# A change to a kernel

A Trainium2 kernel in raw Bass. Each change is traced through the code before it is run; then its result is given, and at the end why.

## The inputs

From the reference program:

~~~python
kernel_name = 'mk_cond_resid_d2_seqx_r4_fb6a28'
~~~

The reference program's inputs, by name, type and shape:

~~~text
x: float32 [4, 512, 256]
cond_1024: float32 [4, 256]
L0_cond_w_q: float32 [256, 256]
L0_cond_b_q: float32 [256]
L0_cond_w_k: float32 [256, 256]
L0_cond_b_k: float32 [256]
L0_cond_w_v: float32 [256, 256]
L0_cond_b_v: float32 [256]
L0_cond_w_o: float32 [256, 256]
L0_cond_b_o: float32 [256]
L0_cond_w_f1: float32 [256, 1024]
L0_cond_b_f1: float32 [1024]
L0_cond_w_f2: float32 [1024, 256]
L0_cond_b_f2: float32 [256]
L0_cond_w_ada: float32 [256, 1536]
L0_cond_b_ada: float32 [1536]
L1_cond_Wx: float32 [256, 1024]
L1_cond_Wh: float32 [256, 1024]
L1_cond_b: float32 [1024]
~~~

## The kernel

This version passes the check below. Parts that the changes do not touch are left out, as marked.

~~~python
import math
from contextlib import ExitStack
import numpy as np
import concourse.bass as bass
from concourse import mybir
F32 = mybir.dt.float32
F16 = mybir.dt.float16
I32 = mybir.dt.int32
ALU = mybir.AluOpType
ACT = mybir.ActivationFunctionType
AX = mybir.AxisListType
B, T, D, H, FF, P = 4, 512, 256, 16, 1024, 128
HD = D // H
KD = D // P
KF = FF // P
NB = T // P
NT = B * NB
HP = H // 2
GC = 4 * D // P
EPS, LN_EPS = 1e-7, 1e-6
MAX_TANH = float(np.float32(1.0 - 1e-5))
REACH = float(np.arctanh(np.float64(MAX_TANH)))
# ... lines 23 to 25 left out
TINY = 1e-30
# ... lines 27 to 29 left out
SERIES_BELOW = 0.01
class Chain:
    def __init__(self, eng, sem, held, per_round):
        self.eng, self.sem, self.held, self.per_round, self.base, self.n = eng, sem, held, per_round, 0, 0
    def round(self, number):
        self.base, self.n = (number - 1) * self.per_round, 0
    def link(self, ins):
        self.n += 1
# ... lines 38 to 76 stand in the diff
    ctx = ExitStack()
    with ctx:
        def sb(name, shape, dt=F32):
            return ctx.enter_context(nc.sbuf_tensor(name, shape, dt))
        def sem(name):
            return ctx.enter_context(nc.semaphore(name))
        wo = sb("wo", [P, KD, D])
        wf1 = sb("wf1", [P, KD, FF])
        wf2 = sb("wf2", [P, KF, D])
        wx = sb("wx", [P, KD, 4 * D])
        wh16 = sb("wh16", [P, 2, KD, 4 * D], F16)
        bo = sb("bo", [P, D])
        bf1c = sb("bf1c", [P, KF])
        bf2 = sb("bf2", [P, D])
        blc = sb("blc", [P, GC])
        blc2 = sb("blc2", [P, GC])
        badac = sb("badac", [P, 6 * KD])
        ident = sb("ident", [P, P])
        ident16 = sb("ident16", [P, P], F16)
        ones = sb("ones", [P, P])
        adac = sb("adac", [P, 6 * KD, B])
        rows = sb("rows", [P, 4, D])
        cst = sb("cst", [P, 3, NT])
        big1 = sb("big1", [P, 8])
        sc = sb("sc", [P, NUMBERS])
        unit = sb("unit", [P, GC])
        h0c = sb("h0c", [P, GC, B])
# ... lines 104 to 108 left out
        mv1 = sb("mv1", [P, 2])
# ... lines 110 to 113 left out
        oT = sb("oT", [P, 2, KD, NB, B, RING])
# ... lines 115 to 120 left out
        uo = sb("uo", [P, 2, D])
        osq = sb("osq", [P, D])
        oS = sb("oS", [P, D])
# ... lines 124 to 130 stand in the diff
        wqkv = place[:, 0:1536].rearrange("p (k a d) -> p k a d", k=KD, a=3)
# ... lines 132 to 138 stand in the diff
        xn = sb("xn", [P, D])
        uT = sb("uT", [P, 2, KD, P])
        usq = sb("usq", [P, KD, P])
        wh = oT[:, :, :, :, :, :].rearrange("p a k w b t -> p (a k w b t)").rearrange("p (k n) -> p k n", k=KD)
        v32 = osq[:].rearrange("p (h e) -> p h e", h=H)
# ... lines 144 to 162 left out
        pV, pM, pP = bank[2], bank[3], bank[4]
        def half_words(i):
            return bank[i].bitcast(F16)
        names = """achain ada_s adap c0t c0t_s consts dinit gp gp_s h0_s h0p held hsc
            l_A l_F l_O l_c l_cc l_gA l_gF l_gO l_hi l_hs l_ig l_init l_lo l_oU l_tA l_tC l_tF l_tO l_x0
            ld_b ld_c ld_h ld_w ld_x0 ld_x1 ld_x2 ld_x3 ld_r0 ld_r1 ld_r2 ln1 ln1z lnr o_d0 o_d1 o_s o_T
# ... lines 169 to 175 stand in the diff
            eng.wait_ge(s[name], value)
            eng.sem_inc(s["held"], 1)
        at = {}
        def num(name, w=1):
            if name not in at:
                at[name] = (sum(v[1] for v in at.values()), w)
                assert sum(v[1] for v in at.values()) <= NUMBERS
# ... lines 183 to 188 stand in the diff
            g = nc.gpsimd
            a, b, c = num(f"a{w}", w), num(f"b{w}", w), num(f"c{w}", w)
            nc_, nd = num(f"nc{w}", w), num(f"nd{w}", w)
            ch.link(g.tensor_tensor(a, m, m, ALU.mult))
            ch.link(g.tensor_tensor(b, a, var, ALU.add))
            ch.link(g.tensor_scalar(nsq, b, float(D), None, ALU.mult))
            power(ch, a, nsq, HALF_UP, w)
            ch.link(g.tensor_scalar(nd, a, EPS, None, ALU.max))
            ch.link(g.tensor_scalar(nc_, nd, MAX_TANH, None, ALU.min))
            ch.link(g.tensor_scalar(a, nc_, 1.0, None, ALU.add))
            ch.link(g.tensor_scalar(b, nc_, -1.0, 1.0, ALU.mult, ALU.add))
            power(ch, c, b, DOWN, w)
            g.tensor_tensor(num(f"z{w}", w), a, c, ALU.mult).then_inc(done, 1)
        def to_norm(ch, w, m, var, k_out, km_out, done, km_out_scaled=True):
            g = nc.gpsimd
            a, b, c = num(f"a{w}", w), num(f"b{w}", w), num(f"c{w}", w)
            nc_, nd, lam, L = num(f"nc{w}", w), num(f"nd{w}", w), num(f"lam{w}", w), num(f"L{w}", w)
            n2, ser = num(f"n2{w}", w), num(f"ser{w}", w)
            power(ch, a, nd, DOWN, w)
            ch.link(g.tensor_tensor(b, L, a, ALU.mult))
            ch.link(g.tensor_scalar(lam, b, 0.5, None, ALU.mult))
            ch.link(g.tensor_tensor(n2, nc_, nc_, ALU.mult))
            ch.link(g.tensor_scalar(ser, n2, 1.0 / 9, 1.0 / 7, ALU.mult, ALU.add))
            for term in (1.0 / 5, 1.0 / 3, 1.0):
                ch.link(g.tensor_tensor(a, ser, n2, ALU.mult))
                ch.link(g.tensor_scalar(ser, a, term, None, ALU.add))
            ch.link(g.tensor_scalar(c, n2, SERIES_BELOW, None, ALU.is_lt))
            ch.link(g.tensor_tensor(a, ser, lam, ALU.subtract))
            ch.link(g.tensor_tensor(b, a, c, ALU.mult))
            ch.link(g.tensor_tensor(a, lam, b, ALU.add))
            ch.link(g.tensor_tensor(b, a, a, ALU.mult))
            ch.link(g.tensor_tensor(c, b, var, ALU.mult))
            ch.link(g.tensor_scalar(b, c, LN_EPS, None, ALU.add))
            power(ch, c, b, HALF_DOWN, w)
            ch.link(g.tensor_tensor(b, a, c, ALU.mult))
            ch.link(g.tensor_tensor(a, b, m, ALU.mult))
            ch.link(g.tensor_copy(k_out, b))
            g.tensor_scalar(km_out, a if km_out_scaled else m, -1.0, None, ALU.mult).then_inc(done, 1)
        def clip(ch, dst, nsq, w, a, b, done=None):
            g = nc.gpsimd
            ch.link(g.tensor_scalar(a, nsq, TINY, None, ALU.max))
            power(ch, b, a, HALF_DOWN, w)
            last = g.tensor_scalar(dst, b, REACH, 1.0, ALU.mult, ALU.min)
            if done is None:
# ... lines 233 to 238 stand in the diff
        def gate_cols(which, r):
            bk, g0, n = GATE_BANKS[which]
            return bk[:, r * n * B * 2:(r + 1) * n * B * 2].rearrange("p (c e) -> p c e", e=2)
        WLOADS = 9
        W1 = 2 * HD + 1
        def x_of(n):
# ... lines 245 to 251 stand in the diff
            sp.dma_start(c0, cond).then_inc(s["ld_c"], 16)
            for j in range(NB):
# ... lines 254 to 256 left out
            sp.dma_start(wo[:], w_o.rearrange("(k p) n -> p k n", p=P)).then_inc(s["ld_w"], 16)
            sp.dma_start(wf1[:], w_f1.rearrange("(k p) n -> p k n", p=P)).then_inc(s["ld_w"], 16)
            sp.dma_start(wf2[:], w_f2.rearrange("(k p) n -> p k n", p=P)).then_inc(s["ld_w"], 16)
            sp.dma_start(wx[:], w_x.rearrange("(k p) n -> p k n", p=P)).then_inc(s["ld_w"], 16)
            sp.dma_start(bf1c[:], b_f1.rearrange("(c p) -> p c", p=P), allow_slow_non_contiguous=True).then_inc(s["ld_w"], 16)
            sp.dma_start(blc[:], b_l.rearrange("(c p) -> p c", p=P), allow_slow_non_contiguous=True).then_inc(s["ld_w"], 16)
            def load_rows(n):
                for b in range(B):
                    sp.dma_start(xr[RING * b:RING * (b + 1), n % 3, :], x[b, RING * n:RING * (n + 1), :]).then_inc(s[f"ld_r{n % 3}"], 16)
# ... lines 266 to 277 left out
        def _(pool):
# ... lines 279 to 317 left out
            def merged(k, r):
                F = lambda name: num(name, 2 * H)[:, k % 2 * H:(k % 2 + 1) * H]
                if r == 2:
# ... lines 321 to 324 left out
                    g.tensor_scalar(num("smn", H), num("ssn", H), REACH * REACH, None, ALU.min).then_inc(s["m_mn"], 1)
# ... lines 326 to 328 left out
                    ch.link(g.tensor_tensor(num("fd", H), num("fr", H), F("rd"), ALU.mult))
                if r == 4:
                    hold(pool, "m_now", k + 1)
                    ch.link(g.tensor_scalar(one("nown"), one("now"), 1.0 / (HEAD * HEAD), None, ALU.mult))
                    clip(ch, one("sow"), one("nown"), 1, one("cam"), one("cbm"))
                    ch.link(g.tensor_scalar(num("fe", H), num("fd", H), one("sow"), None, ALU.mult))
# ... lines 335 to 399 stand in the diff
        def _(pe):
            mm, tr = nc.tensor.matmul, nc.tensor.transpose
# ... lines 402 to 413 left out
            tr(bank[6][0:1, 0:P], big1[:, 2:3], ident[:]).then_inc(s["wmax"], 1)
            pe.wait_ge(s["pk"], 2)
            mm(bank[6][:, 256:257], ones[0:1, :], big1[0:1, 4:5], start=True, stop=True).then_inc(s["wmax"], 1)
# ... lines 417 to 468 left out
            def scores(m):
                k, h = m // H, m % H
                j, b, hp, half = k // B, k % B, h // 2, h % 2
# ... lines 472 to 488 left out
            def attention(t):
                if t - 5 in HEAD_AT:
                    weighted(HEAD_AT[t - 5])
                if t in HEAD_AT:
                    scores(HEAD_AT[t])
            def wait_pM(use, n):
# ... lines 495 to 576 stand in the diff
                    cols = gate_cols(which, r)[:, c * B:(c + 1) * B, :]
                    for kc in range(KD):
                        for half in range(2):
                            last = mm(cols, wh16[:, half, kc, (g0 + c) * P:(g0 + c + 1) * P], hl[:, :, kc, :, 2].rearrange("p e b -> p b e"),
                                      start=False, stop=c == w - 1 and kc == KD - 1 and half == 1, skip_group_check=True)
                return last
            def step(i):
# ... lines 584 to 586 left out
                gate_products(0, i % ROUND).then_inc(s["l_A"], 1)
                gate_products(1, i % ROUND).then_inc(s["l_F"], 1)
                gate_products(2, i % ROUND).then_inc(s["l_O"], 1)
            def out_rows(n):
                pe.wait_ge(s["l_hs"], RING * (n + 1))
                wait_pM("out", n)
# ... lines 593 to 613 stand in the diff
                    mm(pF[:, D:2 * D], ident16[:], zeros[:], start=False, stop=False, skip_group_check=True)
            for t in range(FIRST, T):
                if t >= 0:
                    step(t)
                pieces(t, attention, merged, post, out_rows)
# ... lines 619 to 622 left out
        def _(act):
            A = nc.scalar.activation
# ... lines 625 to 627 left out
            for i, bias in enumerate((b_q, b_k, b_v)):
                act.dma_start(bqkv[:, i, :], bias.partition_broadcast(P)).then_inc(s["ld_b"], 16)
            act.dma_start(bo[:], b_o.partition_broadcast(P)).then_inc(s["ld_b"], 16)
            act.dma_start(bf2[:], b_f2.partition_broadcast(P)).then_inc(s["ld_b"], 16)
            for i, part in enumerate((2, 5, 4, 3)):
                act.dma_start(rows[:, i, :], b_ada[part * D:(part + 1) * D].partition_broadcast(P)).then_inc(s["ld_b"], 16)
# ... lines 634 to 636 left out
            def norm_x(k, b, first):
                if not first:
                    act.wait_ge(s["p_xT"], k)
                A(xn[:], xin[:, bass.ds(k, 1), :].rearrange("p o d -> p (o d)") if not first else xin[:, 0, :], ACT.Identity,
                  scale=kap[:, bass.ds(k, 1)] if not first else kap[:, 0:1],
                  bias=kmn[:, bass.ds(k, 1)] if not first else kmn[:, 0:1]).then_inc(s["p_xn"], 1)
                act.wait_ge(s["p_xT"], k + 1)
                for c in range(KD):
                    last = A(uT[:, 0, c, :], bank[0][:, c * P:(c + 1) * P], ACT.Identity,
                             scale=adac[:, KD + c, bass.ds(b, 1)] if not first else adac[:, KD + c, 0:1],
                             bias=adac[:, c, bass.ds(b, 1)] if not first else adac[:, c, 0:1])
# ... lines 648 to 672 left out
            def attention(t):
                if t - 1 in HEAD_AT:
# ... lines 675 to 677 left out
                    A(weights[:, m % 4, 0, :], bank[m % 2], ACT.Exp, scale=1.0 / (math.sqrt(HD) * QK_UP * QK_UP)).then_inc(s["t_e"], 1)
                if t in HEAD_AT:
# ... lines 680 to 683 left out
                    A(w32[:, m % 4, :], bank[m % 2], ACT.Exp, scale=1.0 / (math.sqrt(HD) * QK_UP * QK_UP)).then_inc(s["t_E"], 1)
            def merged(k, r):
                if r == 1:
                    act.wait_ge(s["t_u"], 2 * k + 2)
# ... lines 688 to 769 stand in the diff
                A(tA[:], gA[:], ACT.Tanh, scale=down).then_inc(s["l_tA"], 1)
                act.wait_ge(s["l_gF"], m)
                A(cmul[:, :, 1], gF[:], ACT.Tanh, scale=down).then_inc(s["l_tF"], 1)
                act.wait_ge(s["l_gO"], m)
                A(tO[:], gO[:], ACT.Tanh, scale=down).then_inc(s["l_tO"], 1)
                act.wait_ge(s["l_c"], m)
                A(tC, cnew[:, :, 2], ACT.Tanh, scale=0.5).then_inc(s["l_tC"], 1)
# ... lines 777 to 781 left out
        def _(v):
# ... lines 783 to 806 left out
            def link(ins):
                nonlocal nv
                nv += 1
                ins.then_inc(s["vchain"], 1)
                v.wait_ge(s["vchain"], nv)
# ... lines 812 to 910 left out
            def attention(t):
# ... lines 912 to 915 left out
                if m % 8 == 7:
                    k, at_ = m // H, m % H // 8 * 8
# ... lines 918 to 922 left out
                    d.reciprocal(num("rd", 2 * H)[:, k % 2 * H + at_:k % 2 * H + at_ + 8], two[:, :, HD]).then_inc(s["t_rd"], 1)
                    halves = bass.AP(two.tensor, two.offset, [two.ap[0], [W1, 8], [1, HD], [HD + 1, 2]])
                    d.tensor_reduce(uo[:, k % 2, at_ * HD:(at_ + 8) * HD].rearrange("p (h e) -> p h e", e=HD), halves,
                                    axis=AX.X, op=ALU.add).then_inc(s["t_u"], 1)
            def merged(k, r):
                by_head = lambda t: t.rearrange("p (h e) -> p h e", e=HD)
                if r == 2:
# ... lines 930 to 932 left out
                    d.tensor_reduce(num("ssh", H), by_head(osq[:]), axis=AX.X, op=ALU.add).then_inc(s["m_ss"], 1)
                if r == 4:
                    v.wait_ge(s["m_mn"], k + 1)
                    d.tensor_reduce(one("now"), num("smn", H), axis=AX.X, op=ALU.add).then_inc(s["m_now"], 1)
                if r == 7:
                    v.wait_ge(s["m_F"], k + 1)
                    if k >= 1:
                        v.wait_ge(s["m_oT"], k)
# ... lines 941 to 966 stand in the diff
                    v.wait_ge(s["n_km"], n + 1)
# ... lines 968 to 994 stand in the diff
                v.wait_ge(s["l_A"], m)
                d.tensor_reduce(gA[:], gate_cols(0, i % ROUND), axis=AX.X, op=ALU.add).then_inc(s["l_gA"], 1)
                v.wait_ge(s["l_F"], m)
                d.tensor_reduce(gF[:], gate_cols(1, i % ROUND), axis=AX.X, op=ALU.add).then_inc(s["l_gF"], 1)
                v.wait_ge(s["l_O"], m)
                d.tensor_reduce(gO[:], gate_cols(2, i % ROUND), axis=AX.X, op=ALU.add).then_inc(s["l_gO"], 1)
                v.wait_ge(s["l_tA"], m)
                d.scalar_tensor_tensor(cadd[:, :, 2], tA[:, 0:8], 1.0, tA[:, 8:16], ALU.add, ALU.mult).then_inc(s["l_ig"], 1)
                v.wait_ge(s["l_ig"], m)
                v.wait_ge(s["l_tF"], m)
                d.tensor_tensor_scan(cnew[:].rearrange("p c e -> p (c e)"), cmul[:].rearrange("p c e -> p (c e)"),
                                     cadd[:].rearrange("p c e -> p (c e)"), 0.0, ALU.mult, ALU.add).then_inc(s["l_c"], 1)
                v.wait_ge(s["l_tO"], m)
                d.tensor_scalar(oU, tO[:], 1.0, 0.5 * H_UP, ALU.add, ALU.mult).then_inc(s["l_oU"], 1)
# ... lines 1009 to 1013 left out
                d.tensor_tensor_scan(lo3, ot3[:].rearrange("p c e -> p (c e)"), hi3, 0.0, ALU.mult, ALU.subtract).then_inc(s["l_lo"], 1)
                d.tensor_copy(cadd[:, :, 0:2], cnew[:, :, 2:3].to_broadcast([P, KD * B, 2])).then_inc(s["l_cc"], 1)
                n = i // RING
                d.tensor_tensor(hs[:, n % 2, :, :, i % RING], by_k(oU), by_k(tC), ALU.mult).then_inc(s["l_hs"], 1)
            def out_rows(n):
# ... lines 1019 to 1021 left out
                d.scalar_tensor_tensor(ot[n % 2], pM[:, 0:D], 1.0 / H_UP, X_of(n), ALU.mult, ALU.add).then_inc(s["o_s"], 1)
            v.wait_ge(s["p_kT"], NT + 1)
# ... lines 1024 to 1032 stand in the diff
            out_rows(NT - 1)
_INS = ["x", "cond_1024"] + [f"L0_cond_{n}" for n in ("w_q", "b_q", "w_k", "b_k", "w_v", "b_v", "w_o", "b_o", "w_f1", "b_f1",
                                                        "w_f2", "b_f2", "w_ada", "b_ada")] + ["L1_cond_Wx", "L1_cond_Wh", "L1_cond_b"]
# ... lines 1036 to 1050 left out
~~~

## The check

Each version is built for the chip and then run in the instruction-level simulator with its race detector on. The run must end, and the outputs must be finite and agree with the reference within bounds. A version can fail by a data race, a semaphore race, a deadlock, NaN or inf, wrong values, a read of memory that it has not written, or a refusal by the build. The simulator fills memory that was never written with NaN and refuses most reads of bytes that still belong to an earlier tile.

## Change 1, to the kernel above

~~~diff
--- before.py
+++ after.py
@@ -38,39 +38,48 @@
         ins.then_inc(self.sem, 1)
         self.eng.wait_ge(self.sem, self.base + self.n)
         self.eng.sem_inc(self.held, 1)
+    def send(self, ins):
+        self.n += 1
+        ins.then_inc(self.sem, 1)
     def full(self):
         assert self.n == self.per_round, (self.n, self.per_round)
 NUMBERS = 800
-FIRST = -126
-PAUSE = 48
+FIRST = -147
+PAUSE = 65
+ROW_TILE = 64
+SETTLE = 12
 HEADS = B * NB * H
 RING = 32
 ROUND = 16
 LN2 = math.log(2.0)
-LIGHT, HEAVY, EARLY = 3000, 3600, 1300
+WF1_AT = (26, 27, 28, 29, 30, 31, 33, 34)
+WF2_AT = (35, 36, 37, 42, 42, 43, 43, 44)
+GATES_AT = (57, 58, 59, 60, 61, 62, 63, 63)
+WANTED, EARLY = 2900, 1300
 def head_slot(n):
     block = n // (B * H)
     i = n % (B * H)
-    return (FIRST + i, i, 64 + 2 * i, 192 + 2 * i)[block]
+    return (FIRST + i, FIRST + B * H + i, 19 + 2 * i, 147 + 2 * i)[block]
 def merged_slot(k):
     return head_slot(H * k + H - 1) + 6
 HEAD_AT = {head_slot(n): n for n in range(HEADS)}
-PM_READ = {"merged": "m_oc", "rows": "n_n1", "norm": "n_nfc", "out": "o_s"}
+PM_READ = {"merged": ("m_oc", 1), "rows": ("n_v", 1), "norm": ("n_nfc", 1), "gates": ("n_xc", GC), "out": ("o_s", 1)}
 PM_ORDER = [use for slot, rank, use in sorted(
-    [(merged_slot(k) + 8, 0, ("merged", k)) for k in range(NT)] +
-    [(RING * n - PAUSE, 2, ("rows", n)) for n in range(NT)] +
-    [(RING * n - PAUSE + 30, 1, ("norm", n)) for n in range(NT)] +
-    [(RING * n + RING + 1, 3, ("out", n)) for n in range(NT)])]
+    [(merged_slot(k) + SETTLE, 0, ("merged", k)) for k in range(NT)] +
+    [(RING * n - PAUSE + 1, 2, ("rows", n)) for n in range(NT)] +
+    [(RING * n - PAUSE + 38, 1, ("norm", n)) for n in range(NT)] +
+    [(RING * n - PAUSE + 57, 1, ("gates", n)) for n in range(NT)] +
+    [(RING * n + RING + 4, 3, ("out", n)) for n in range(NT)])]
 def pieces(g, attention, merged, post, out):
     attention(g)
     for k in range(NT):
-        if 0 <= g - merged_slot(k) <= 8:
+        if 0 <= g - merged_slot(k) <= SETTLE:
             merged(k, g - merged_slot(k))
     newest = (g + PAUSE) // RING
     for n in (newest - 1, newest):
-        if 0 <= n < NT and g + PAUSE - RING * n < PAUSE:
+        if 0 <= n < NT and g + PAUSE - RING * n < ROW_TILE:
             post(n, g + PAUSE - RING * n)
-    if g > RING and g % RING == 1:
+    if g > RING and g % RING == 4:
         out(g // RING - 1)
 def bass_hyperbolic_block_then_lstm(nc, x, cond, w_q, b_q, w_k, b_k, w_v, b_v, w_o, b_o, w_f1, b_f1, w_f2, b_f2,
                                     w_ada, b_ada, w_x, w_h, b_l, out):
@@ -124,7 +133,7 @@
         wada = qTs[:, 0:6].rearrange("p n h t -> p (n h t)").bitcast(F32).rearrange("p (k n) -> p k n", k=KD)
         arena = sb("arena", [P, (NT + 1) * D])
         xin = arena[:].rearrange("p (t d) -> p t d", d=D)
-        xw = arena[:, 0:2 * RING * GC * B].rearrange("p (t g b) -> p t g b", g=GC, b=B)
+        xw = arena[:, 0:2 * RING * GC * B].rearrange("p (g b t) -> p g b t", g=GC, b=B)
         fT = arena[:, 2048:3072].rearrange("p (c t) -> p c t", c=KF)
         fsq = arena[:, 3072:4096].rearrange("p (c t) -> p c t", c=KF)
         place = sb("place", [P, 3584])
@@ -132,7 +141,7 @@
         bqkv = place[:, 1536:2304].rearrange("p (a d) -> p a d", a=3)
         lin = place[:, 2304:3072].rearrange("p (a d) -> p a d", a=3)
         qk = place[:, 3072:3584].rearrange("p (a d) -> p a d", a=2)
-        gaA, gaB, a2, un, spare, trA, trB, trC, trD, XTf, ot0, ot1 = (place[:, i * D:(i + 1) * D] for i in range(12))
+        gaA, gaB, a2, un, spare, trA, trB, trC, trD, XTf, ot0, ot1, vA = (place[:, i * D:(i + 1) * D] for i in range(13))
         ot = (ot0, ot1)
         XT = XTf.rearrange("p (k t) -> p k t", k=KD)
         tmp = sb("tmp", [P, FF])
@@ -169,7 +178,7 @@
             p_ct p_f p_fq p_h p_h2 p_hk p_hq p_kT p_kc p_lin p_ln p_mm p_n p_ns p_q p_qT p_qc p_qk p_r p_s1 p_s2 p_sq p_ss p_su
             p_uT p_usq p_v p_vh p_vl p_xT p_xn pchain pk st1 vchain wmax
             t_S t_E t_e t_l t_AV t_rd t_u m_sq m_ss m_mn m_now m_F m_oS m_oT m_oc
-            n_wo n_n1 n_xq n_ga n_n2 n_xa n_ar n_th n_ab n_w n_x2 n_s6 n_st n_z n_zi n_y n_E n_km n_u0 n_un n_nu n_su n_us n_uT n_uc
+            n_wo n_v n_n1 n_xq n_ga n_n2 n_xa n_ar n_th n_ab n_w n_x2 n_s6 n_st n_z n_zi n_y n_E n_km n_u0 n_un n_nu n_su n_us n_uT n_uc
             n_f n_fc n_fsq n_f2 n_nf n_nfc n_sf n_a2 n_ga2 n_n3 n_xa2 n_ar2 n_th2 n_ab2 n_x3 n_X n_XT n_Xc n_g n_xc""".split()
         s = {n: sem("s_" + n) for n in names}
         def hold(eng, name, value):
@@ -183,6 +192,7 @@
             o, w = at[name]
             return sc[:, o:o + w]
         HALF_DOWN, HALF_UP, DOWN = 0, 1, 2
+        one = lambda name: num(name, 1)
         def power(ch, dst, src, which, w):
             ch.link(nc.gpsimd.tensor_tensor(dst, src, cst[:, which, 0:w], ALU.pow))
         def to_ratio(ch, w, m, var, nsq, done):
@@ -233,6 +243,41 @@
                 ch.link(last)
             else:
                 last.then_inc(done, 1)
+        def row_ratio(ch, n):
+            g = nc.gpsimd
+            m, var, nsq = mv1[:, 0:1], mv1[:, 1:2], one(f"x2q{n % 2}")
+            ch.link(g.tensor_scalar(one("tb"), m, m, var, ALU.mult, ALU.add))
+            ch.link(g.tensor_scalar(nsq, one("tb"), float(D), None, ALU.mult))
+            power(ch, one("ta"), nsq, HALF_UP, 1)
+            ch.send(g.tensor_scalar(one("nd1"), one("ta"), EPS, None, ALU.max))
+            ch.link(g.tensor_scalar(one("nc1"), one("ta"), EPS, MAX_TANH, ALU.max, ALU.min))
+            ch.link(g.tensor_scalar(one("tb"), one("nc1"), -1.0, 1.0, ALU.mult, ALU.add))
+            power(ch, one("tc"), one("tb"), DOWN, 1)
+            g.tensor_scalar(one("z1"), one("nc1"), 1.0, one("tc"), ALU.add, ALU.mult).then_inc(s["n_z"], 1)
+        def row_series(ch):
+            g = nc.gpsimd
+            ch.send(g.tensor_scalar(one("z2"), one("z1"), 2.0, None, ALU.mult))
+            ch.send(g.tensor_tensor(one("ndi"), one("nd1"), cst[:, DOWN, 0:1], ALU.pow))
+            ch.send(g.tensor_scalar(one("negm"), mv1[:, 0:1], -1.0, None, ALU.mult))
+            ch.send(g.tensor_copy(one("varn"), mv1[:, 1:2]))
+            ch.link(g.tensor_tensor(one("nn"), one("nc1"), one("nc1"), ALU.mult))
+            ch.send(g.tensor_scalar(one("small"), one("nn"), SERIES_BELOW, None, ALU.is_lt))
+            ch.link(g.tensor_scalar(one("ser"), one("nn"), 1.0 / 9, 1.0 / 7, ALU.mult, ALU.add))
+            for term in (1.0 / 5, 1.0 / 3, 1.0):
+                ch.link(g.tensor_scalar(one("ser"), one("ser"), one("nn"), term, ALU.mult, ALU.add))
+        def row_scale(ch, done):
+            g = nc.gpsimd
+            ch.send(g.tensor_scalar(one("la"), one("lE"), -2.0, one("z2"), ALU.mult, ALU.add))
+            ch.link(g.tensor_tensor(one("lb"), one("z1"), one("lE"), ALU.add))
+            power(ch, one("lc"), one("lb"), DOWN, 1)
+            ch.link(g.tensor_scalar(one("L1"), one("la"), one("lc"), one("ly"), ALU.mult, ALU.add))
+            ch.link(g.tensor_scalar(one("lam"), one("L1"), one("ndi"), 0.5, ALU.mult, ALU.mult))
+            ch.link(g.tensor_tensor(one("ta"), one("ser"), one("lam"), ALU.subtract))
+            ch.link(g.tensor_scalar(one("lamf"), one("ta"), one("small"), one("lam"), ALU.mult, ALU.add))
+            ch.link(g.tensor_tensor(one("tb"), one("lamf"), one("lamf"), ALU.mult))
+            ch.link(g.tensor_scalar(one("tc"), one("tb"), one("varn"), LN_EPS, ALU.mult, ALU.add))
+            power(ch, one("ta"), one("tc"), HALF_DOWN, 1)
+            g.tensor_tensor(one("kapn"), one("lamf"), one("ta"), ALU.mult).then_inc(done, 1)
         CHUNK = (0, 1, 6, 7, 2, 3, 4, 5)
         UNIT = (0.5,) * 2 + (1.0,) * 2 + (0.5,) * 4
         GATE_BANKS = ((pA, 0, 4), (pF, 4, 2), (pO, 6, 2))
@@ -245,7 +290,6 @@
             return xr[:, n % 3, :]
         def X_of(n):
             return X[:, n % 3, :]
-        one = lambda name: num(name, 1)
         block = ctx.enter_context(nc.Block())
         @block.sync
         def _(sp):
@@ -335,65 +379,59 @@
                     g.tensor_scalar(num("F", H), num("fe", H), 1.0 / HEAD, None, ALU.mult).then_inc(s["m_F"], 1)
             def mobius_arg(ch, p, done):
                 N = lambda name: one(name + p)
-                clip(ch, N("s1"), N("n1"), 1, N("ca"), N("cb"))
-                ch.link(g.tensor_scalar(N("ca"), N("n2"), TINY, None, ALU.max))
-                power(ch, N("n2i"), N("ca"), HALF_DOWN, 1)
-                ch.link(g.tensor_tensor(N("cb"), N("ca"), N("n2i"), ALU.mult))
-                g.tensor_tensor(N("ar"), N("cb"), N("s1"), ALU.mult).then_inc(s[done], 1)
+                ch.send(g.tensor_scalar(N("ca"), N("n1"), TINY, None, ALU.max))
+                ch.link(g.tensor_scalar(N("cd"), N("n2"), TINY, None, ALU.max))
+                ch.send(g.tensor_tensor(N("cb"), N("ca"), cst[:, HALF_DOWN, 0:1], ALU.pow))
+                ch.link(g.tensor_tensor(N("n2i"), N("cd"), cst[:, HALF_DOWN, 0:1], ALU.pow))
+                ch.link(g.tensor_scalar(N("s1"), N("cb"), REACH, 1.0, ALU.mult, ALU.min))
+                g.tensor_scalar(N("ar"), N("cd"), N("n2i"), N("s1"), ALU.mult, ALU.mult).then_inc(s[done], 1)
             def mobius_factors(ch, p, nsq_x, done):
                 N = lambda name: one(name + p)
+                ch.send(g.tensor_scalar(N("nb"), nsq_x, -1.0, 1.0, ALU.mult, ALU.add))
+                ch.send(g.tensor_tensor(N("y2"), N("th"), N("th"), ALU.mult))
                 ch.link(g.tensor_tensor(N("fac"), N("th"), N("n2i"), ALU.mult))
-                ch.link(g.tensor_tensor(N("y2"), N("th"), N("th"), ALU.mult))
-                ch.link(g.tensor_tensor(N("xy"), N("fac"), N("xa"), ALU.mult))
-                ch.link(g.tensor_scalar(N("cc"), N("xy"), 2.0, 1.0, ALU.mult, ALU.add))
-                ch.link(g.tensor_tensor(N("cd"), N("cc"), N("y2"), ALU.add))
-                ch.link(g.tensor_tensor(N("ca"), nsq_x, N("y2"), ALU.mult))
-                ch.link(g.tensor_tensor(N("cb"), N("ca"), N("cc"), ALU.add))
-                ch.link(g.tensor_scalar(N("ca"), N("cb"), EPS, None, ALU.max))
-                power(ch, N("den"), N("ca"), DOWN, 1)
-                ch.link(g.tensor_tensor(N("al"), N("cd"), N("den"), ALU.mult))
-                ch.link(g.tensor_scalar(N("cb"), nsq_x, -1.0, 1.0, ALU.mult, ALU.add))
-                ch.link(g.tensor_tensor(N("cc"), N("cb"), N("fac"), ALU.mult))
-                g.tensor_tensor(N("be"), N("cc"), N("den"), ALU.mult).then_inc(s[done], 1)
+                ch.link(g.tensor_scalar(N("xy"), N("xa"), 2.0, N("fac"), ALU.mult, ALU.mult))
+                ch.send(g.tensor_scalar(N("cu"), N("y2"), 1.0, N("xy"), ALU.add, ALU.add))
+                ch.link(g.tensor_scalar(N("cv"), N("y2"), nsq_x, N("xy"), ALU.mult, ALU.add))
+                ch.link(g.tensor_scalar(N("cw"), N("cv"), 1.0, EPS, ALU.add, ALU.max))
+                power(ch, N("den"), N("cw"), DOWN, 1)
+                g.tensor_tensor(N("al"), N("cu"), N("den"), ALU.mult).then_inc(s[done], 1)
+                g.tensor_scalar(N("be"), N("fac"), N("nb"), N("den"), ALU.mult, ALU.mult).then_inc(s[done], 1)
             def post(n, r):
-                if r == 1:
+                if r == 5:
                     hold(pool, "n_n1", n + 1)
                     hold(pool, "n_n2", n + 1)
                     mobius_arg(ch, "A", "n_ar")
-                if r == 4:
+                if r == 7:
                     hold(pool, "n_xa", n + 1)
                     hold(pool, "n_xq", n + 1)
                     hold(pool, "n_th", n + 1)
                     mobius_factors(ch, "A", one("xq"), "n_ab")
-                if r == 8:
+                if r == 12:
                     hold(pool, "n_st", n + 1)
-                    to_ratio(ch, 1, mv1[:, 0:1], mv1[:, 1:2], one("x2q"), s["n_z"])
-                if r == 10:
+                    row_ratio(ch, n)
+                    hold(pool, "n_z", n + 1)
+                    row_series(ch)
+                if r == 15:
                     hold(pool, "n_zi", n + 1)
                     g.tensor_scalar(one("ly"), one("zi"), LN2 / 2.0 ** 23, -LN2 * (127.0 - 0.043), ALU.mult, ALU.add).then_inc(s["n_y"], 1)
-                if r == 12:
+                if r == 17:
                     hold(pool, "n_y", n + 1)
                     hold(pool, "n_E", n + 1)
-                    ch.link(g.tensor_tensor(one("la"), one("z1"), one("lE"), ALU.subtract))
-                    ch.link(g.tensor_tensor(one("lb"), one("z1"), one("lE"), ALU.add))
-                    power(ch, one("lc"), one("lb"), DOWN, 1)
-                    ch.link(g.tensor_tensor(one("lb"), one("la"), one("lc"), ALU.mult))
-                    ch.link(g.tensor_scalar(one("la"), one("lb"), 2.0, None, ALU.mult))
-                    ch.link(g.tensor_tensor(one("L1"), one("la"), one("ly"), ALU.add))
-                    to_norm(ch, 1, mv1[:, 0:1], mv1[:, 1:2], one("kapn"), one("negm"), s["n_km"], km_out_scaled=False)
-                if r == 21:
+                    row_scale(ch, s["n_km"])
+                if r == 23:
                     hold(pool, "n_nu", n + 1)
                     clip(ch, one("sun"), one("nun"), 1, one("cau"), one("cbu"), s["n_su"])
-                if r == 31:
+                if r == 42:
                     hold(pool, "n_nfc", n + 1)
                     clip(ch, one("sfn"), one("nfn"), 1, one("caf"), one("cbf"), s["n_sf"])
-                if r == 34:
+                if r == 48:
                     hold(pool, "n_n3", n + 1)
                     mobius_arg(ch, "B", "n_ar2")
-                if r == 37:
+                if r == 50:
                     hold(pool, "n_xa2", n + 1)
                     hold(pool, "n_th2", n + 1)
-                    mobius_factors(ch, "B", one("x2q"), "n_ab2")
+                    mobius_factors(ch, "B", one(f"x2q{n % 2}"), "n_ab2")
             for t in range(FIRST, T):
                 pieces(t, lambda t: None, merged, post, lambda n: None)
         @block.tensor
@@ -495,82 +533,85 @@
                 before = PM_ORDER.index((use, n)) - 1
                 if before >= 0:
                     kind, i = PM_ORDER[before]
-                    pe.wait_ge(s[PM_READ[kind]], i + 1)
+                    read, each = PM_READ[kind]
+                    pe.wait_ge(s[read], each * (i + 1))
             def merged(k, r):
-                if r == 8:
+                if r == SETTLE:
                     pe.wait_ge(s["m_oS"], k + 1)
                     wait_pM("merged", k)
                     for c in range(KD):
                         last = tr(pM[:, c * P:(c + 1) * P], oS[:, c * P:(c + 1) * P], ident[:])
                     last.then_inc(s["m_oT"], 1)
             def post(n, r):
-                if r == 0:
-                    pe.wait_ge(s["m_oc"], B * (n // B + 1))
-                    wait_pM("rows", n)
-                    for kc in range(KD):
-                        mm(pM[:, 0:D], oT[:, n // B % 2, kc, n % B, :, :].rearrange("p b t -> p (b t)"), wo[:, kc, :], start=kc == 0, stop=False,
-                           skip_group_check=True)
-                    mm(pM[:, 0:D], ones[0:1, :], bo[0:1, :], start=False, stop=True, skip_group_check=True).then_inc(s["n_wo"], 1)
-                if r == 24:
+                if r in (1, 2):
+                    kc = r - 1
+                    if kc == 0:
+                        pe.wait_ge(s["m_oc"], B * (n // B + 1))
+                        wait_pM("rows", n)
+                    last = mm(pM[:, 0:D], oT[:, n // B % 2, kc, n % B, :, :].rearrange("p b t -> p (b t)"), wo[:, kc, :], start=kc == 0, stop=kc == KD - 1,
+                              skip_group_check=True)
+                    if kc == KD - 1:
+                        last.then_inc(s["n_wo"], 1)
+                if r == 25:
                     pe.wait_ge(s["n_us"], n + 1)
                     if n >= 1:
-                        pe.wait_ge(s["n_xc"], 4 * n)
+                        pe.wait_ge(s["n_Xc"], n)
+                        pe.wait_ge(s["n_a2"], n)
                     for c in range(KD):
                         last = tr(pP[:, c * P:(c + 1) * P], un[:, c * P:(c + 1) * P], ident[:])
                     last.then_inc(s["n_uT"], 1)
-                if 25 <= r < 29:
-                    i = r - 25
+                if r in WF1_AT:
+                    c = WF1_AT.index(r)
                     pe.wait_ge(s["n_uc"], n + 1)
-                    if i > 0:
-                        pe.wait_ge(s["n_fc"], 4 * n + i)
-                    for c in (2 * i, 2 * i + 1):
-                        for kc in range(KD):
-                            last = mm(pP[:, c % 4 * P:(c % 4 + 1) * P], wf1[:, kc, c * P:(c + 1) * P], uT[:, 0, kc, :],
-                                      start=kc == 0, stop=kc == KD - 1, skip_group_check=True)
+                    if c > 0:
+                        pe.wait_ge(s["n_fc"], KF * n + c)
+                    for kc in range(KD):
+                        last = mm(pP[:, c % 4 * P:(c % 4 + 1) * P], wf1[:, kc, c * P:(c + 1) * P], uT[:, 0, kc, :],
+                                  start=kc == 0, stop=kc == KD - 1, skip_group_check=True)
                     last.then_inc(s["n_f"], 1)
-                if 29 <= r < 33:
-                    i = r - 29
-                    if i == 0:
-                        pe.wait_ge(s["n_fc"], 4 * n + 4)
-                    for kc in (2 * i, 2 * i + 1):
+                for kc in range(KF):
+                    if r == WF2_AT[kc]:
+                        if kc == 0:
+                            pe.wait_ge(s["n_fc"], KF * n + KF)
                         last = mm(pP[:, 0:D], fT[:, kc, :], wf2[:, kc, :], start=kc == 0, stop=kc == KF - 1, skip_group_check=True)
-                    if i == 3:
-                        last.then_inc(s["n_f2"], 1)
-                if r in (30, 31):
-                    if r == 30:
-                        pe.wait_ge(s["n_fsq"], 2 * n + 2)
+                        if kc == KF - 1:
+                            last.then_inc(s["n_f2"], 1)
+                if 38 <= r < 42:
+                    if r == 38:
                         wait_pM("norm", n)
-                    for c in range(4 * (r - 30), 4 * (r - 30) + 4):
+                    pe.wait_ge(s["n_fsq"], 2 * n + 1 + (r - 38) // 2)
+                    for c in (2 * (r - 38), 2 * (r - 38) + 1):
                         last = mm(pM[:, 0:1], fsq[:, c, :], ones[:, 0:1], start=c == 0, stop=c == KF - 1, skip_group_check=True)
-                    if r == 31:
+                    if r == 41:
                         last.then_inc(s["n_nf"], 1)
-                if r == 41:
+                if r == 56:
                     pe.wait_ge(s["n_X"], n + 1)
                     for c in range(KD):
                         last = tr(pP[:, c * P:(c + 1) * P], X_of(n)[:, c * P:(c + 1) * P], ident[:])
                     last.then_inc(s["n_XT"], 1)
-                if 42 <= r < 46:
-                    i = r - 42
-                    pe.wait_ge(s["n_Xc"], n + 1)
-                    if i > 0:
-                        pe.wait_ge(s["n_xc"], 4 * n + i)
-                    for gi in (2 * i, 2 * i + 1):
+                for gi in range(GC):
+                    if r == GATES_AT[gi]:
+                        if gi == 0:
+                            pe.wait_ge(s["n_Xc"], n + 1)
+                            wait_pM("gates", n)
+                        else:
+                            pe.wait_ge(s["n_xc"], GC * n + gi)
                         c = CHUNK[gi]
                         for kc in range(KD):
-                            last = mm(pP[:, gi % 4 * P:(gi % 4 + 1) * P], wx[:, kc, c * P:(c + 1) * P], XT[:, kc, :],
+                            last = mm(pM[:, gi % 4 * P:(gi % 4 + 1) * P], wx[:, kc, c * P:(c + 1) * P], XT[:, kc, :],
                                       start=kc == 0, stop=kc == KD - 1, skip_group_check=True)
-                    last.then_inc(s["n_g"], 1)
+                        last.then_inc(s["n_g"], 1)
             def put_round(i):
                 n = i // RING
-                pe.wait_ge(s["n_xc"], 4 * n + 4)
+                pe.wait_ge(s["n_xc"], GC * n + GC)
                 if i == 0:
                     pe.wait_ge(s["l_x0"], 1)
                 at_ = i % (2 * RING)
                 for (bk, g0, w), read in zip(GATE_BANKS, ("l_gA", "l_gF", "l_gO")):
                     if i > 0:
                         pe.wait_ge(s[read], i)
-                    mm(bk[:, 0:ROUND * w * B * 2].rearrange("p (t c e) -> p t c e", t=ROUND, e=2)[:, :, :, 0], ident[:],
-                       xw[:, at_:at_ + ROUND, g0:g0 + w, :].rearrange("p t g b -> p t (g b)"), start=True, stop=True, skip_group_check=True)
+                    mm(bk[:, 0:ROUND * w * B * 2].rearrange("p (t c e) -> p c t e", t=ROUND, e=2)[:, :, :, 0], ident[:],
+                       xw[:, g0:g0 + w, :, at_:at_ + ROUND].rearrange("p g b t -> p (g b) t"), start=True, stop=True, skip_group_check=True)
             def gate_products(which, r):
                 bk, g0, w = GATE_BANKS[which]
                 for c in range(w):
@@ -593,21 +634,24 @@
                 for kc in range(KD):
                     last = tr(pM[:, kc * P:(kc + 1) * P], hs[:, n % 2, kc, :, :].rearrange("p b t -> p (b t)"), ident[:])
                 last.then_inc(s["o_T"], 1)
-            def streamed(t):
-                cols = 256 * (t >= 0) + 264 * (t - 5 in HEAD_AT) + 512 * (t in HEAD_AT) + 256 * (t % RING == 1 and t > RING)
-                cols += 2048 * (t >= 0 and (t + 1) % ROUND == 0)
+            def beside(t):
+                cols, us = 264 * (t - 5 in HEAD_AT) + 512 * (t in HEAD_AT), 0.33 * (t - 5 in HEAD_AT) + 0.45 * (t in HEAD_AT)
+                cols, us = cols + 256 * (t % RING == 4 and t > RING), us + 0.25 * (t % RING == 4 and t > RING)
                 for k in range(NT):
-                    cols += 256 * (t - merged_slot(k) == 8)
+                    cols, us = cols + 256 * (t - merged_slot(k) == SETTLE), us + 0.25 * (t - merged_slot(k) == SETTLE)
                 for r in ((t + PAUSE) % RING, (t + PAUSE) % RING + RING):
-                    if r < PAUSE and 0 <= (t + PAUSE - r) // RING < NT:
-                        cols += 3072 * (r == 0) + 256 * (r in (24, 41)) + 2048 * (25 <= r < 33 or 42 <= r < 46)
-                return cols
+                    if r < ROW_TILE and 0 <= (t + PAUSE - r) // RING < NT:
+                        large = 1024 * ((r in (1, 2)) + (r in WF1_AT) + WF2_AT.count(r) + GATES_AT.count(r))
+                        cols, us = cols + large + 256 * (r in (25, 56)), us + large / 2100 + 0.25 * (r in (25, 56)) + 0.75 * (38 <= r < 42)
+                if t >= 0 and (t + 1) % ROUND == 0:
+                    cols, us = cols + 2048, us + 1.0
+                return cols, us
             def keep_busy(t):
-                cols = streamed(t)
-                wanted = LIGHT if cols < 2048 else HEAVY
-                if t < 0:
-                    wanted = EARLY if t in HEAD_AT else 0
-                count = max(0, -((cols - wanted) // D))
+                cols, us = beside(t)
+                if t >= 0:
+                    count = int(min((WANTED - 256 - cols) / D, (1.2 - us) * 2400 / D))
+                else:
+                    count = (EARLY - cols) // D if t in HEAD_AT else 0
                 if count > 0 and t >= 0:
                     pe.wait_ge(s["l_gF"], t + 1)
                 for i in range(count):
@@ -688,82 +732,81 @@
                     if k >= 1:
                         act.wait_ge(s["m_ss"], k)
                     A(osq[:], uo[:, k % 2, :], ACT.Square).then_inc(s["m_sq"], 1)
-                if r == 8:
+                if r == SETTLE:
                     act.wait_ge(s["m_oT"], k + 1)
                     j, b = k // B, k % B
                     if j >= 2:
                         act.wait_ge(s["n_wo"], B * (j - 1))
                     A(oT[:, j % 2, :, :, b, :], pM[:, 0:D].rearrange("p (c w t) -> p c w t", c=KD, t=RING), ACT.Copy).then_inc(s["m_oc"], 1)
             def post(n, r):
-                if r == 0:
+                if r == 2:
                     if n >= 1:
                         act.wait_ge(s["n_nu"], n)
+                        act.wait_ge(s["n_ab"], 2 * n)
                     act.wait_ge(s[f"ld_r{n % 3}"], 16 * B * (n // 3 + 1))
                     A(trB, x_of(n), ACT.Square, accum_out=one("xq")).then_inc(s["n_xq"], 1)
-                if r == 1:
-                    act.wait_ge(s["n_ga"], n + 1)
+                if r == 3:
+                    act.wait_ge(s["n_v"], n + 1)
                     if n >= 1:
                         act.wait_ge(s["n_n2"], n)
-                    A(trA, pM[:, 0:D], ACT.Square, accum_out=one("n1A")).then_inc(s["n_n1"], 1)
+                    A(trA, vA, ACT.Square, accum_out=one("n1A")).then_inc(s["n_n1"], 1)
+                if r == 4:
+                    act.wait_ge(s["n_ga"], n + 1)
                     act.wait_ge(s["n_n1"], n + 1)
                     A(trA, gaA, ACT.Square, accum_out=one("n2A")).then_inc(s["n_n2"], 1)
-                if r == 4:
+                if r == 6:
                     act.wait_ge(s["n_ar"], n + 1)
                     A(one("thA"), one("arA"), ACT.Tanh).then_inc(s["n_th"], 1)
-                if r == 7:
-                    act.wait_ge(s["n_ab"], n + 1)
+                if r == 9:
+                    act.wait_ge(s["n_ab"], 2 * n + 1)
                     if n >= 3:
                         act.wait_ge(s["o_s"], n - 2)
                     A(X_of(n), x_of(n), ACT.Copy, scale=one("alA")).then_inc(s["n_w"], 1)
-                if r == 12:
+                if r == 16:
                     act.wait_ge(s["n_y"], n + 1)
                     A(one("lE"), one("ly"), ACT.Exp).then_inc(s["n_E"], 1)
-                if r == 21:
+                if r == 22:
                     act.wait_ge(s["n_un"], n + 1)
                     act.wait_ge(s["n_xq"], n + 1)
                     A(trB, un, ACT.Square, accum_out=one("nun")).then_inc(s["n_nu"], 1)
-                if r == 23:
+                if r == 24:
                     act.wait_ge(s["n_su"], n + 1)
                     act.wait_ge(s["n_nu"], n + 1)
                     A(un, un, ACT.Copy, scale=one("sun")).then_inc(s["n_us"], 1)
-                if r == 24:
+                if r == 25:
                     act.wait_ge(s["n_uT"], n + 1)
                     A(uT[:, 0, :, :].rearrange("p c t -> p (c t)"), pP[:, 0:D], ACT.Copy).then_inc(s["n_uc"], 1)
-                if 25 <= r < 29:
-                    i = r - 25
-                    act.wait_ge(s["n_f"], 4 * n + i + 1)
-                    if n >= 1 and i == 0:
+                if r in WF1_AT:
+                    c = WF1_AT.index(r)
+                    act.wait_ge(s["n_f"], KF * n + c + 1)
+                    if n >= 1 and c == 0:
                         act.wait_ge(s["n_f2"], n)
-                    for c in (2 * i, 2 * i + 1):
-                        last = A(fT[:, c, :], pP[:, c % 4 * P:(c % 4 + 1) * P], ACT.Identity, bias=bf1c[:, c:c + 1])
-                    last.then_inc(s["n_fc"], 1)
-                if r in (27, 29):
-                    half = (r - 27) // 2
-                    act.wait_ge(s["n_fc"], 4 * n + 2 + 2 * half)
+                    A(fT[:, c, :], pP[:, c % 4 * P:(c % 4 + 1) * P], ACT.Identity, bias=bf1c[:, c:c + 1]).then_inc(s["n_fc"], 1)
+                if r in (37, 39):
+                    half = (r - 37) // 2
+                    act.wait_ge(s["n_fc"], KF * n + 4 + 4 * half)
                     if n >= 1:
                         act.wait_ge(s["n_nf"], n)
                     A(fsq[:, 4 * half:4 * half + 4, :], fT[:, 4 * half:4 * half + 4, :], ACT.Square).then_inc(s["n_fsq"], 1)
-                if r == 34:
+                if r == 45:
                     act.wait_ge(s["n_a2"], n + 1)
                     if n >= 1:
                         act.wait_ge(s["n_n3"], n)
                     A(trC, a2, ACT.Square, accum_out=one("n1B"))
+                if r == 46:
                     act.wait_ge(s["n_ga2"], n + 1)
                     A(trD, gaB, ACT.Square, accum_out=one("n2B")).then_inc(s["n_n3"], 1)
-                if r == 37:
+                if r == 49:
                     act.wait_ge(s["n_ar2"], n + 1)
                     A(one("thB"), one("arB"), ACT.Tanh).then_inc(s["n_th2"], 1)
-                if r == 41:
+                if r == 56:
                     act.wait_ge(s["n_XT"], n + 1)
                     A(XTf, pP[:, 0:D], ACT.Copy).then_inc(s["n_Xc"], 1)
-                if 42 <= r < 46:
-                    i = r - 42
-                    act.wait_ge(s["n_g"], 4 * n + i + 1)
-                    for gi in (2 * i, 2 * i + 1):
-                        last = A(xw[:, n % 2 * RING:(n % 2 + 1) * RING, gi, :].rearrange("p t b -> p b t"),
-                                 pP[:, gi % 4 * P:(gi % 4 + 1) * P].rearrange("p (b t) -> p b t", b=B),
-                                 ACT.Identity, scale=unit[:, gi:gi + 1], bias=blc2[:, gi:gi + 1])
-                    last.then_inc(s["n_xc"], 1)
+                for gi in range(GC):
+                    if r == GATES_AT[gi]:
+                        act.wait_ge(s["n_g"], GC * n + gi + 1)
+                        A(xw[:, gi, :, n % 2 * RING:(n % 2 + 1) * RING], pM[:, gi % 4 * P:(gi % 4 + 1) * P].rearrange("p (b t) -> p b t", b=B),
+                          ACT.Identity, scale=unit[:, gi:gi + 1], bias=blc2[:, gi:gi + 1]).then_inc(s["n_xc"], 1)
             def step(i):
                 m = i + 1
                 act.wait_ge(s["l_gA"], m)
@@ -941,26 +984,32 @@
                     d.tensor_tensor(by_head(oS[:]), by_head(uo[:, k % 2, :]), num("F", H).unsqueeze(2).to_broadcast([P, H, HD]),
                                     ALU.mult).then_inc(s["m_oS"], 1)
             def post(n, r):
-                if r == 0:
+                if r == 2:
                     v.wait_ge(s["n_wo"], n + 1)
                     if n >= 1:
+                        v.wait_ge(s["n_n1"], n)
+                    d.tensor_tensor(vA, pM[:, 0:D], bo[:], ALU.add).then_inc(s["n_v"], 1)
+                if r == 3:
+                    v.wait_ge(s["n_v"], n + 1)
+                    if n >= 1:
                         v.wait_ge(s["n_n2"], n)
-                    d.tensor_tensor(gaA, pM[:, 0:D], rows[:, 0, :], ALU.mult).then_inc(s["n_ga"], 1)
-                if r == 1:
+                    d.tensor_tensor(gaA, vA, rows[:, 0, :], ALU.mult).then_inc(s["n_ga"], 1)
+                if r == 4:
                     v.wait_ge(s[f"ld_r{n % 3}"], 16 * B * (n // 3 + 1))
                     v.wait_ge(s["n_ga"], n + 1)
                     if n >= 1:
                         v.wait_ge(s["n_xa"], n)
                     d.scalar_tensor_tensor(spare, x_of(n), 1.0, gaA, ALU.mult, ALU.mult, accum_out=one("xaA")).then_inc(s["n_xa"], 1)
-                if r == 7:
+                if r == 10:
                     v.wait_ge(s["n_w"], n + 1)
+                    v.wait_ge(s["n_ab"], 2 * n + 2)
                     d.scalar_tensor_tensor(X_of(n), gaA, one("beA"), X_of(n), ALU.mult, ALU.add).then_inc(s["n_x2"], 1)
-                if r == 8:
+                if r == 11:
                     v.wait_ge(s["n_x2"], n + 1)
                     d.bn_stats(mv6[:], X_of(n)).then_inc(s["n_s6"], 1)
                     v.wait_ge(s["n_s6"], n + 1)
                     d.bn_aggr(mv1[:], mv6[:]).then_inc(s["n_st"], 1)
-                if r == 10:
+                if r == 14:
                     v.wait_ge(s["n_z"], n + 1)
                     d.tensor_copy(one("zi"), one("z1").bitcast(I32)).then_inc(s["n_zi"], 1)
                 if r == 20:
@@ -968,27 +1017,33 @@
                     if n >= 1:
                         v.wait_ge(s["n_uT"], n)
                     d.scalar_tensor_tensor(un, X_of(n), one("negm"), rows[:, 2, :], ALU.add, ALU.mult).then_inc(s["n_u0"], 1)
+                if r == 21:
                     v.wait_ge(s["n_u0"], n + 1)
                     d.scalar_tensor_tensor(un, un, one("kapn"), rows[:, 3, :], ALU.mult, ALU.add).then_inc(s["n_un"], 1)
-                if r == 31:
+                if r == 41:
                     v.wait_ge(s["n_nf"], n + 1)
                     d.tensor_copy(one("nfn"), pM[:, 0:1]).then_inc(s["n_nfc"], 1)
-                if r == 33:
+                if r == 44:
                     v.wait_ge(s["n_f2"], n + 1)
                     v.wait_ge(s["n_sf"], n + 1)
                     if n >= 1:
                         v.wait_ge(s["n_n3"], n)
                     d.scalar_tensor_tensor(a2, pP[:, 0:D], one("sfn"), bf2[:], ALU.mult, ALU.add).then_inc(s["n_a2"], 1)
+                if r == 45:
                     v.wait_ge(s["n_a2"], n + 1)
                     d.tensor_tensor(gaB, a2, rows[:, 1, :], ALU.mult).then_inc(s["n_ga2"], 1)
-                if r == 34:
+                if r == 46:
                     v.wait_ge(s["n_ga2"], n + 1)
                     v.wait_ge(s["n_xa"], min(n + 2, NT))
+                    if n >= 1:
+                        v.wait_ge(s["n_ab2"], 2 * n)
                     d.scalar_tensor_tensor(spare, X_of(n), 1.0, gaB, ALU.mult, ALU.mult, accum_out=one("xaB")).then_inc(s["n_xa2"], 1)
-                if r == 40:
-                    v.wait_ge(s["n_ab2"], n + 1)
+                if r == 54:
+                    v.wait_ge(s["n_ab2"], 2 * n + 1)
                     d.scalar_tensor_tensor(X_of(n), X_of(n), one("alB"), x_of(n), ALU.mult, ALU.add).then_inc(s["n_x3"], 1)
+                if r == 55:
                     v.wait_ge(s["n_x3"], n + 1)
+                    v.wait_ge(s["n_ab2"], 2 * n + 2)
                     d.scalar_tensor_tensor(X_of(n), gaB, one("beB"), X_of(n), ALU.mult, ALU.add).then_inc(s["n_X"], 1)
             def step(i):
                 m = i + 1
@@ -1024,9 +1079,9 @@
             v.wait_ge(s["p_qT"], NT)
             for t in range(FIRST, T):
                 if t == 0:
-                    v.wait_ge(s["n_xc"], 4)
+                    v.wait_ge(s["n_xc"], GC)
                     v.wait_ge(s["h0_s"], 1)
-                    d.tensor_tensor(xw[:, 0], xw[:, 0], h0c[:], ALU.add).then_inc(s["l_x0"], 1)
+                    d.tensor_tensor(xw[:, :, :, 0], xw[:, :, :, 0], h0c[:], ALU.add).then_inc(s["l_x0"], 1)
                 if t >= 0:
                     step(t)
                 pieces(t, attention, merged, post, out_rows)
~~~

### Trace

1. Hunks in order.
 - `Chain.send`: increments the chain semaphore with no wait.
 - Constants: FIRST -147, PAUSE 65, ROW_TILE 64, SETTLE 12, the `*_AT` tables, `head_slot`, `PM_READ` as pairs, `PM_ORDER`, `pieces`.
 - `xw` is laid out as (g b t); `vA` is a 13th slice of `place`; `n_v` is a new semaphore.
 - New Pool helpers `row_ratio`, `row_series`, `row_scale`; `mobius_*` rewritten, with `n_ab` and `n_ab2` raised twice per tile.
 - PE: `wait_pM` multiplies by `each`; `merged`, `post` (gates move from pP to pM), `put_round` and the busy filler change.
 - ACT: `post` is re-slotted, with one `n_xc` per gate chunk.
 - DVE: `vA = pM + bo` replaces the bias matmul; `x0` uses the new `xw` indexing.

2. `send`. Question: can a later read miss a sent value? `link` waits for `base + n`, and `n` counts the sends too. In `row_ratio`, `nd1` is sent and the link on `nc1` waits for both. In `row_series` the last op is a link. In `row_scale`, `la` is sent and the link on `lb` covers it. In `mobius_factors`, `cu` is sent and the links on `cv`, `cw` and `den` follow before `al` reads it. Closed.

3. `n_ab` twice per tile. For n=0, `al` raises it to 1 and `be` to 2. ACT waits `2 * n + 1` and reads only `alA`; DVE waits `2 * n + 2` before `beA`. All increments come from Pool; the Trainium skill's PSUM page gives the GpSimdE queue as strict FIFO, so 1 stands for `al`. ACT's rewrite of `xq` waits `2 * n`, after the previous tile's readers. Closed.

4. `vA`. Slice 12 is columns 3072:3328 of `place`, which holds 3584, over the old `qk` at 3072:3584. First write: DVE at r=2 of tile 0, after `n_wo` ≥ 1. PE raised that after `m_oc` ≥ 4, which comes after the first block's attention, itself fed by the prologue. Later writes wait `n_n1` ≥ n, the ACT read; DVE's own read at r=3 is followed by ACT's r=4 chain. It is an SBUF output with one PSUM input (pM) and one SBUF input, legal on VectorE. Closed.

5. pP. Transposes at r=25 wait `n_Xc` ≥ n and `n_a2` ≥ n, the last reads of the previous tile. For WF1 chunk c, PE waits `n_fc` ≥ 8n+c, so ACT's read of the previous chunk is over before the bank is written again. WF2 starts at `n_fc` ≥ 8n+8. The X transposes at r=56 wait `n_X`, behind DVE's read of pP into `a2`. No two engines meet in the bank there.

6. `xw`. It takes 2·32·8·4 = 2048 columns and `fT` begins at 2048. ACT writes `[:, gi, :, t-range]`, `put_round` reads (g b) by t, and the gate view (t c e) → c t matches. `x0` adds over `[:, :, :, 0]` in (g, b) order like `h0c`. Consistent.

7. The shared pM order. `wait_pM` finds the entry before the caller in `PM_ORDER` and waits `each * (i + 1)`. Question: do the listed slots agree with the order in which PE issues the work, and is each use wholly issued before the next one waits for it? With r = g + 65 - 32n, rows n starts at g = 32n-64, norm at 32n-27, gates at 32n-8 and out at 32n+36, as listed. But gates is not a point: `GATES_AT = (57, 58, 59, 60, 61, 62, 63, 63)` spreads it over g = 32n-8 … 32n-2, with chunks 6 and 7 both at the last slot. Any entry inside that span would wait for chunks not yet issued.

8. Spans checked against `merged`, which transposes at `merged_slot(k) + 12`, that is `head_slot(16k+15) + 18`.
 - Block 0 (k=0..3): `FIRST + i`, i = 15, 31, 47, 63: slots -114, -98, -82, -66. No pM post use is open; rows 0 is at -64 and follows.
 - Block 1 (k=4..7): -147 + 64 + i + 18: slots -50, -34, -18, -2.
 - Block 2: 19 + 2i + 18: 67, 99, 131, 163. Block 3: 195, 227, 259, 291. All are 3 mod 32.
 Rows occupy 0 and 1 mod 32, norm 5 to 8, gates 24 to 30, out 4. Blocks 2 and 3 miss all these. Slots -50 and -18 are 14 mod 32, clear. Slot -34 is 30 mod 32, but gates of tile -1 do not exist. Slot -2 is 30 mod 32, and gates 0 occupies -8 … -2.

9. That slot by hand, g = -2. `merged_slot(7)`: n = 127, block 1, i = 63, `head_slot` = -147 + 64 + 63 = -20, plus 6 gives -14; g - (-14) = 12 = SETTLE, so PE takes the `merged` branch for k=7. `newest` = 63 // 32 = 1, so n=0 is visited with r = 63.
 In `pieces`, the loop over `merged` runs before the loop over `post`. So PE issues `pe.wait_ge(s["m_oS"], 8)`, then `wait_pM("merged", 7)`.
 `PM_ORDER` near there: rows 1 (-32), norm 0 (-27), merged 6 (-18), gates 0 (-8), merged 7 (-2), rows 2 (0). The predecessor is ("gates", 0); `PM_READ["gates"]` is ("n_xc", GC), GC = 4·256/128 = 8, so PE waits for `n_xc` ≥ 8.
 Chunks issued so far by r=62 are gi 0 to 5. ACT raises `n_xc` once per chunk, each after `n_g` ≥ gi+1, so it can reach only 6. Chunks 6 and 7 need matmuls PE issues in `post(0, 63)`, later in the same slot and so after this wait.

10. Could another increment lift `n_xc`? Its only printed increment is ACT's gate activation. ACT at g=-2 takes `merged(7, 12)` first and waits `m_oT` ≥ 8, which PE raises only after the blocked wait. Even without that, it would wait `n_g` ≥ 7, which PE has not raised. PE waits for ACT, and ACT for PE. The rank field does not help: it breaks ties only between equal slots, and gates 0 is entered at -8.

11. Anything earlier? `norm` spans -27 to -24 for tile 0 with no merge inside; rows 0 needs `m_oc` ≥ 4, met by merged 3 at -66. `xaB` waits `n_xa` ≥ n+2: tile n+1's r=4 is at 32n-29, before tile n's r=46 at 32n-19. None of these stops the run sooner.

12. Forecast: the run proceeds to slot -2, where PE holds at `n_xc` ≥ 8 while only 6 can be raised. This is fixed by program order, so it happens on every schedule. No race was found ahead of it. The expected first failure is a hang.

Verdict before the run: it deadlocks (chance of passing: 3 in 100).

### Result

The version deadlocked.

~~~text
DeadlockException: Deadlock detected!
simulate(): machine quiescent with 37 timeline(s) still parked — deadlock:
  core 0 I-1045: parked on SemWait { wait: SyncWait { sync_type: semaphore, id: 203, ant_name: Some("s_n_n1"), wait_mode: sem_ge_imm, wait_value: Some(3), wait_reg: None }, receive_overhead_ns: 8 }
  core 0 I-30056: parked on SemWait { wait: SyncWait { sync_type: semaphore, id: 199, ant_name: Some("s_m_oT"), wait_mode: sem_ge_imm, wait_value: Some(8), wait_reg: None }, receive_overhead_ns: 8 }
  core 0 I-36861: parked on SemWait { wait: SyncWait { sync_type: semaphore, id: 246, ant_name: Some("s_n_xc"), wait_mode: sem_ge_imm, wait_value: Some(8), wait_reg: None }, receive_overhead_ns: 11 }
[cut]
~~~

## Trying a fix

Steps 7 to 10 found it. The third wait, `s_n_xc` at 8, is PE's `wait_pM("merged", 7)` at slot -2; only 6 chunks exist. `s_m_oT` at 8 is ACT's merge 7, and `s_n_n1` at 3 concerns tile 2. The list is cut. `GATES_AT` must finish by r=62.

~~~diff
--- before.py
+++ after.py
@@ -55,5 +55,5 @@
 WF1_AT = (26, 27, 28, 29, 30, 31, 33, 34)
 WF2_AT = (35, 36, 37, 42, 42, 43, 43, 44)
-GATES_AT = (57, 58, 59, 60, 61, 62, 63, 63)
+GATES_AT = (57, 58, 59, 60, 61, 61, 62, 62)
 WANTED, EARLY = 2900, 1300
 def head_slot(n):
~~~

Gates 0 now ends at slot -3, so PE has issued all eight chunks and ACT can reach `n_xc` 8 before merge 7 waits at -2. No other pM use meets the shortened span. Two chunks share r=61 and two r=62, but PE and ACT loop over them in the same order, as they did at 63. Space and counts stay the same. The remaining risk is a fault beyond slot -2, in left-out lines or in the values. Chance of passing: 82 in 100.

The patched version passed the check.

The pass confirms that, with gates 0 wholly issued before slot -2, nothing else stops the run; the patched version was not run on a chip. The patch cures the fault and gives up a little spreading: two slots now carry two chunks, not one. `PM_ORDER` still lists start slots only. "is PE's" is too firm: VectorE's `v.wait_ge(s["n_xc"], GC)` prints the same wait. "must finish by r=62" holds only while merge 7 stays at -2 and `pieces` calls `merged` before `post`.

## Why change 1 failed

The rule comes from the code: a queue must not wait for a value that a count can reach only through that queue's own later instructions. Before the change the gate products went to pP, outside `PM_ORDER`, so no merge waited for them. A chip would hang too (not run), since the waits are in the program and matmuls start and complete in program order by the Trainium skill's page "TensorE: Matmul & The Clock Gate".

The trace in hindsight. The forecast was right. Steps 9 and 10 decided it, and they hold.

Step 5 is slightly false: "for WF1 chunk c, PE waits `n_fc` ≥ 8n+c" does not hold at c = 0, where `if c > 0` skips it and `n_uc` ≥ n+1 is the wait. The finding does not rest on it.

Step 4's account of the first block being fed by the prologue rests on left-out lines. The result settles that nothing stopped the run before this deadlock; the patched version's pass settles, for the simulator, the closures of steps 2 to 6.

To carry over. When a buffer's users are ordered by a table of start slots, and one user's work is spread over several slots, check that no other entry falls inside that span, including the last slot and the call order within it.
